# A change to a kernel

A Trainium2 kernel in raw Bass. Each change is traced through the code before it is run; then its result is given, and at the end why.

## The inputs

The reference program's inputs, by name, type and shape:

~~~text
L0_attn_x: float32 [4, 1024, 128]
L0_attn_ln1_w: float32 [128]
L0_attn_ln1_b: float32 [128]
L0_attn_ln2_w: float32 [128]
L0_attn_ln2_b: float32 [128]
L0_attn_time_decay: float32 [128]
L0_attn_time_first: float32 [128]
L0_attn_tmk: float32 [128]
L0_attn_tmv: float32 [128]
L0_attn_tmr: float32 [128]
L0_attn_att_kw: float32 [128, 128]
L0_attn_att_vw: float32 [128, 128]
L0_attn_att_rw: float32 [128, 128]
L0_attn_att_ow: float32 [128, 128]
L0_attn_f_tmk: float32 [128]
L0_attn_f_tmr: float32 [128]
L0_attn_f_kw: float32 [512, 128]
L0_attn_f_rw: float32 [128, 128]
L0_attn_f_vw: float32 [128, 512]
L0_ffn_Wr: float32 [8, 128]
L0_ffn_W1: float32 [8, 512, 128]
L0_ffn_b1: float32 [8, 512]
L0_ffn_W2: float32 [8, 128, 512]
L0_ffn_b2: float32 [8, 128]
~~~

## The kernel

This version passes the check below. Parts that the changes do not touch are left out, as marked.

~~~python
import numpy as np
import concourse.bass as bass
from concourse import mybir
from contextlib import ExitStack
P = 128
BATCH, TIME, CH = 4, 1024, 128
TOK = 512
NT = TOK // P
CHUNKS = BATCH * TIME // TOK
PAIR = TIME // TOK
EXP = 8
HID = 512
HC = HID // P
EPS = 1e-5
NEG_BIG = -1e38
MASKED = -3e38
(LN1_W, LN1_B, LN2_W, LN2_B, DECAY, FIRST, TMK, TMV, TMR, F_TMK, F_TMR) = range(11)
# ... lines 18 to 23 stand in the diff
def pair_count(e, j):
    flat = [v for row in BY_VECTOR for v in row]
    n = e * PAIRS + j
    return sum(v == flat[n] for v in flat[:n + 1])
EVENTS = dict(
    up_done=EXP * HC, y_done=EXP, k_ps=1, v_ps=1, r_ps=1, xnT_ps=1, zT_ps=1, logit_ps=1, wT_ps=1,
    o_ps=1, h2T_ps=1, fr_ps=1, fk_ps=HC, fv_ps=1, fin_ps=1,
    gelu_done=EXP * HC, k_sb=1, v_sb=1, h1_ready=1, exp_done=1, rt_ready=1, ed_ready=1, wT_sb=1,
    h2_ready=1, th_ready=1, x_hi_ready=1, act_hi=EXP * PAIRS - VECTOR_PAIRS, relu_done=HC, kk_ready=HC,
    y_taken=EXP, xsplit=1, dve_lo=VECTOR_PAIRS, stat1=1, norm1=1, mix1=1, args_ready=1, logit_sb=1, ed_arg=1, w_ready=1,
    rw_ready=1, bb_ready=1, x1_ready=1, stat2=1, norm2=1, mix2=1, fin_ready=1, out_ready=1,
    moe_added=EXP - 1, rstd1=1, rstd2=1, n2_ready=1, den_ready=1, xs_ready=1,
# ... lines 36 to 38 left out
AHEAD = dict(
    tensor=("fin_ps", "fk_ps", "fv_ps", "o_ps"), vector=("fin_ready", "mix2", "out_ready"),
    gpsimd=("moe_added",), sync=("out_stored",),
)
def build(nc, x, vec, projs, fk, fv, wr, w1, b1, w2, b2, out):
# ... lines 44 to 46 left out
    with ctx:
        def sb(name, shape, dt=f32):
            return ctx.enter_context(nc.sbuf_tensor(name, shape, dt))
# ... lines 50 to 53 left out
        proj_sb = sb("proj_sb", [P, len(PROJ), P])
        fk_sb = sb("fk_sb", [P, HID])
        fv_sb = sb("fv_sb", [P, HC, P])
# ... lines 57 to 66 left out
        xn_tok = [sb(f"xn_tok{i}", [P, NT, CH]) for i in range(2)]
        z_tok = sb("z_tok", [P, NT, CH])
        x1_tok = sb("x1_tok", [P, NT, CH])
        z2_tok = z_tok
        xs_tok = sb("xs_tok", [P, NT, CH])
        bn1, bn2 = sb("bn1", [P, NT, 6]), sb("bn2", [P, NT, 6])
        mv1, mv2 = sb("mv1", [P, NT, 2]), sb("mv2", [P, NT, 2])
        ve1, ve2 = sb("ve1", [P, NT]), sb("ve2", [P, NT])
        ra, rb, rz = sb("ra", [P, NT]), sb("rb", [P, NT]), sb("rz", [P, NT])
        r2 = sb("r2", [P, NT])
        lg = sb("lg", [P, NT, EXP])
        lg2 = sb("lg2", [P, NT, EXP])
        eq, tie = sb("eq", [P, NT, EXP]), sb("tie", [P, NT, EXP])
        eq2, tie2 = sb("eq2", [P, NT, EXP]), sb("tie2", [P, NT, EXP])
        pick1, pick2 = sb("pick1", [P, NT, EXP]), sb("pick2", [P, NT, EXP])
        m1, m2 = sb("m1", [P, NT]), sb("m2", [P, NT])
        f1, f2 = sb("f1", [P, NT]), sb("f2", [P, NT])
        gap, ed = sb("gap", [P, NT]), sb("ed", [P, NT])
        dn, g1, g2 = sb("dn", [P, NT]), sb("g1", [P, NT]), sb("g2", [P, NT])
        wa, wb = sb("wa", [P, NT, EXP]), sb("wb", [P, NT, EXP])
        w_tok = sb("w_tok", [P, NT, EXP])
        wT = sb("wT", [EXP, TOK])
        w_bc = sb("w_bc", [P, EXP, TOK])
        x_hi = [sb(f"x_hi{i}", [P, TOK], f32r) for i in range(2)]
        x_lo = [sb(f"x_lo{i}", [P, TOK], f32r) for i in range(2)]
        h1 = [sb(f"h1_{i}", [P, 1 + TOK]) for i in range(2)]
# ... lines 93 to 117 stand in the diff
        S = {name: sem(name) for name in EVENTS}
        vec_in, wr_in, late_in = sem("vec_in"), sem("wr_in"), sem("late_in")
        const_ready, dve_const, negw_ready = sem("const_ready"), sem("dve_const"), sem("negw_ready")
        wr_rounded, wr_split = sem("wr_rounded"), sem("wr_split")
        UNITS = 2 * EXP
        unit_in = [sem(f"unit_in{u}") for u in range(UNITS)]
        roundings = sem("roundings")
        unit_rounded, unit_split = sem("unit_rounded"), sem("unit_split")
        def unit_raw(u):
            return ex[:, u % 12, :] if u % 12 < 4 else w_bc[:, u - 4, :]
# ... lines 128 to 130 left out
        def until(eng, name, b, off, k):
            n = EVENTS[name]
            least = n * off + k
            ahead = n if any(name in names for names in AHEAD.values()) else 0
            if isinstance(b, int):
                if PAIR * n * b + least > 0:
                    eng.wait_ge(S[name], PAIR * n * b + least + ahead)
            else:
                assert least + ahead > 0, (name, off, k)
                eng.wait_ge(S[name], b * (PAIR * n) + (least + ahead))
# ... lines 141 to 146 stand in the diff
                count[0] += 1
# ... lines 148 to 173 stand in the diff
            return not isinstance(b, int) or 0 <= PAIR * b + off < CHUNKS
        def bcast(t):
            return t[:].rearrange("p (n o) -> p n o", o=1).to_broadcast([P, NT, EXP])
        block = ctx.enter_context(nc.Block())
        @block.sync
        def _(sp):
# ... lines 180 to 185 left out
            def spread(q, half):
                name = ("w_spread_a", "w_spread_b")[half]
                until(sp, "y_taken", 0, q - 1, EXP // 2 * (half + 1))
                es = slice(half * EXP // 2, (half + 1) * EXP // 2)
                sp.dma_start(w_bc[:, es, :], w_dram[q:q + 1, es, :].to_broadcast([P, EXP // 2, TOK]))\
                  .then_inc(S[name], 16)
            def keep_w(q):
                until(sp, "wT_sb", 0, q, 1)
                sp.dma_start(w_dram[q], wT[:]).then_inc(S["w_stored"], 16)
                until(sp, "w_stored", 0, q, 16)
            def load(q):
                until(sp, "xs_ready", 0, q - 2, 1)
                until(sp, "x_loaded", 0, q - 1, 16)
                sp.dma_start(x_tok[q % 2][:], x_t[q]).then_inc(S["x_loaded"], 16)
            def store(q):
                until(sp, "out_ready", 0, q, 1)
                sp.dma_start(out_t[q], xs_tok[:]).then_inc(S["out_stored"], 16)
# ... lines 203 to 208 left out
            load(1)
            for u in range(8, 12):
                load_unit(u)
            for u in range(12, UNITS):
                sp.wait_ge(unit_split, u - 12 + 1)
                load_unit(u)
            keep_w(0)
            sp.wait_ge(unit_split, 8)
            spread(0, 0)
            sp.wait_ge(unit_split, 12)
            spread(0, 1)
            for q in range(CHUNKS):
# ... lines 221 to 231 stand in the diff
        @block.tensor
        def _(pe):
            def split_mm(dst, w_h, w_l, a_h, a_l):
                nc.tensor.matmul(dst, w_h, a_h, start=True, stop=False)
                nc.tensor.matmul(dst, w_h, a_l, start=False, stop=False)
                return nc.tensor.matmul(dst, w_l, a_h, start=False, stop=True)
            def up(b, off, e):
                for m in range(HC):
                    i = HC * e + m
                    if i == 0:
                        until(pe, "xsplit", b, off, 1)
# ... lines 243 to 249 left out
            def down(b, off, e):
                until(pe, "y_taken", b, off, e)
                for m in range(HC):
# ... lines 253 to 258 left out
                    last = nc.tensor.matmul(Y[:], w_l, g_hi[:, e % 2, m, :], start=False, stop=(m == HC - 1))
                last.then_inc(S["y_done"], 1)
            def turn(dst, src, name):
                for n in range(NT):
                    last = nc.tensor.transpose(dst[:, n * P:(n + 1) * P], src(n), ident[:])
# ... lines 264 to 274 stand in the diff
                                    wr_hi[:], wr_lo[:])
                last.then_inc(S["logit_ps"], 1)
            def turn_w(b, off):
                until(pe, "w_ready", b, off, 1)
# ... lines 279 to 286 stand in the diff
                    up(b, off, e + 1)
                elif has(b, off + 1):
                    up(b, off + 1, 0)
                if e == 0:
                    if first:
                        pe.wait_ge(late_in, 16 * 3)
# ... lines 293 to 355 stand in the diff
            pe.wait_ge(unit_split, 1)
            up(0, 0, 0)
            pe.wait_ge(wr_split, 1)
            router(0, 0)
# ... lines 360 to 367 stand in the diff
            act.dma_start(fk_sb[:], fk).then_inc(late_in, 16)
            act.dma_start(fv_sb[:], fv).then_inc(late_in, 16)
            def gelu(b, off, e):
                def round_pair(j):
                    until(act, "gelu_done", b, off, HC * e + 2 * j + 2)
# ... lines 373 to 375 left out
                for m in range(HC):
                    i = HC * e + m
# ... lines 378 to 395 left out
            def front(b, off):
                until(act, "xnT_ps", b, off, 1)
                until(act, "up_done", b, off - 2, EXP * HC)
                nc.scalar.activation(x_hi[off % 2][:], A[2][:], ACT.Copy).then_inc(S["x_hi_ready"], 1)
                until(act, "zT_ps", b, off, 1)
                scaled(b, off, h1, A[3][:], LN1_W, LN1_B, "h1_ready", "mix1")
            def take_w(b, off):
                until(act, "wT_ps", b, off, 1)
                until(act, "w_stored", b, off - 1, 16)
                nc.scalar.activation(wT[:], A[1][0:EXP, :], ACT.Copy).then_inc(S["wT_sb"], 1)
            def slot(b, off, e):
                if e + 1 < EXP:
                    gelu(b, off, e + 1)
                elif has(b, off + 1):
                    gelu(b, off + 1, 0)
                if e == 0:
                    until(act, "k_ps", b, off, 1)
                    until(act, "rw_ready", b, off - 1, 1)
# ... lines 414 to 421 stand in the diff
                if e == 2:
# ... lines 423 to 441 stand in the diff
                            nc.scalar.activation(kk[:, j - 1, :], kk[:, j - 1, :], ACT.Square)\
                              .then_inc(S["kk_ready"], 1)
            act.wait_ge(vec_in, 16 * 3)
# ... lines 445 to 448 left out
            front(0, 0)
            gelu(0, 0, 0)
            take_w(0, 0)
            schedule(act, slot)
        @block.vector
        def _(dve):
            V = nc.vector
            step, after, restart = steps(dve, dve_step)
            def stats(src, bn, mv, ve, name):
                for n in range(NT):
                    t = step(V.bn_stats(bn[:, n, :], src[:, n, :]))
                for n in range(NT):
                    after(t - NT + 1 + n)
                    u = step(V.bn_aggr(mv[:, n, :], bn[:, n, :]))
                after(u)
                V.tensor_scalar(ve[:].rearrange("p (n o) -> p n o", o=1), mv[:, :, 1:2], EPS, None, ALU.add)\
                 .then_inc(S[name], 1)
            def normalize(dst, src, mv, r):
                for n in range(NT):
                    last = V.tensor_scalar(dst[:, n, :], src[:, n, :], mv[:, n, 0:1], r[:, n:n + 1],
                                           ALU.subtract, ALU.mult)
                return last
            def front_stats(b, off):
                until(dve, "x_loaded", b, off, 16)
                stats(x_tok[off % 2], bn1, mv1, ve1, "stat1")
            def front_norm(b, off):
                until(dve, "rstd1", b, off, 1)
                until(dve, "h2T_ps", b, off - 2, 1)
                until(dve, "zT_ps", b, off - 1, 1)
                normalize(xn_tok[off % 2], x_tok[off % 2], mv1, ra)
                normalize(z_tok, x_tok[off % 2], mv1, rz).then_inc(S["norm1"], 1)
            def split_x(b, off):
                until(dve, "x_hi_ready", b, off, 1)
                V.tensor_tensor(x_lo[off % 2][:], A[2][:], x_hi[off % 2][:].bitcast(f32), ALU.subtract)\
                 .then_inc(S["xsplit"], 1)
            def split_g(b, off, e, j):
                if not BY_VECTOR[e][j]:
                    return
                until(dve, "pool_hi", b, off, pair_count(e, j))
                part = slice(2 * j, 2 * j + 2)
                V.tensor_tensor(g_lo[:, e % 2, part, :], g_raw[:, part, :], g_hi[:, e % 2, part, :].bitcast(f32),
                                ALU.subtract).then_inc(S["dve_lo"], 1)
            def mixes(h, diff, outs, name):
                now, before = h[:, 1:1 + TOK], h[:, 0:TOK]
                after(step(V.tensor_tensor(diff[:], now, before, ALU.subtract)))
                for dst, mu in outs:
                    last = V.scalar_tensor_tensor(out=dst[:], in0=diff[:], scalar=vec_sb[:, mu:mu + 1], in1=before,
                                                  op0=ALU.mult, op1=ALU.add)
                last.then_inc(S[name], 1)
            def mix1(b, off):
# ... lines 499 to 505 stand in the diff
                after(step(V.tensor_tensor(same[:], src[:], bcast(peak), ALU.is_equal)))
                after(step(V.tensor_tensor(tie_[:], same[:], rank[:].rearrange("p (o e) -> p o e", o=1)
                                           .to_broadcast([P, NT, EXP]), ALU.mult)))
                after(step(V.tensor_reduce(out=f[:], in_=tie_[:], op=ALU.max, axis=AX.X)))
                after(step(V.tensor_tensor(pick[:], tie_[:], bcast(f), ALU.is_equal)))
            def choose(b, off):
                until(dve, "logit_ps", b, off, 1)
                V.tensor_copy(lg[:].rearrange("p n e -> p (n e)"), A[1][:, 0:NT * EXP]).then_inc(S["logit_sb"], 1)
                until(dve, "logit_sb", b, off, 1)
                first_best(lg, m1, eq, tie, f1, pick1)
                after(step(V.scalar_tensor_tensor(out=lg2[:], in0=pick1[:], scalar=MASKED, in1=lg[:],
                                                  op0=ALU.mult, op1=ALU.add)))
# ... lines 518 to 520 left out
            def weigh(b, off):
                until(dve, "ed_ready", b, off, 1)
                after(step(V.tensor_scalar(dn[:], ed[:], 1.0, None, ALU.add)))
                after(step(V.reciprocal(g1[:], dn[:])))
                t = step(V.tensor_tensor(g2[:], ed[:], g1[:], ALU.mult))
                u = step(V.tensor_tensor(wa[:], pick1[:], bcast(g1), ALU.mult))
                after(t)
                v = step(V.tensor_tensor(wb[:], pick2[:], bcast(g2), ALU.mult))
# ... lines 529 to 535 stand in the diff
                for t, start in ((pp, NEG_BIG), (aa, 0.0), (bb, 0.0)):
                    s = step(V.tensor_copy(t[:, 0:1], t[:, TOK:TOK + 1]) if off % 2 else V.memset(t[:, 0:1], start))
                after(s)
                half_step[0] = step(V.tensor_tensor_scan(
                    pp[:, 1:1 + TOK], negw[:, 0:1].to_broadcast([P, TOK]), kT[:], pp[:, 0:1], ALU.add, ALU.max))
# ... lines 541 to 548 stand in the diff
                after(m)
                V.tensor_tensor(ex[:, E1, :], before, pm[:], ALU.subtract)
                V.scalar_tensor_tensor(out=ex[:, E2, :], in0=kT[:], scalar=u, in1=pm[:],
                                       op0=ALU.add, op1=ALU.subtract).then_inc(S["args_ready"], 1)
# ... lines 553 to 559 stand in the diff
            def scan_values(b, off):
# ... lines 561 to 566 stand in the diff
                until(dve, "rt_ready", b, off, 1)
                until(dve, "n2_ready", b, off, 1)
                after(half_step[0])
                t = step(V.tensor_tensor(num[:], num[:], n2[:], ALU.add))
                until(dve, "den_ready", b, off, 1)
                step(V.reciprocal(den[:, HALVES[0]], den[:, HALVES[0]]))
                after(t)
                half_step[0] = step(V.scalar_tensor_tensor(out=num[:], in0=rt[:], scalar=1.0, in1=num[:],
                                                           op0=ALU.add, op1=ALU.mult))
            def receptance_rest(b, off):
                t = step(V.reciprocal(den[:, HALVES[1]], den[:, HALVES[1]]))
                after(t)
                V.scalar_tensor_tensor(out=rw[:], in0=num[:], scalar=0.5, in1=den[:], op0=ALU.mult, op1=ALU.mult)\
                 .then_inc(S["rw_ready"], 1)
            def take_y(b, off, e):
# ... lines 582 to 665 stand in the diff
                V.tensor_tensor(unit_part(u, w1_lo, w2_lo), unit_raw(u), unit_part(u, w1_hi, w2_hi).bitcast(f32),
                                ALU.subtract).then_inc(unit_split, 1)
            signal_ahead(dve, "vector")
            for t in (h1[0], h2[0]):
                V.memset(t[:, 0:1], 0.0).then_inc(dve_const, 1)
            front_stats(0, 0)
            dve.wait_ge(wr_rounded, 1)
            V.tensor_tensor(wr_lo[:], wr_sb[:], wr_hi[:].bitcast(f32), ALU.subtract).then_inc(wr_split, 1)
            front_norm(0, 0)
            split_unit(0)
            split_x(0, 0)
            split_unit(1)
            choose(0, 0)
# ... lines 679 to 681 left out
            weigh(0, 0)
            split_g(0, 0, 0, 0)
            split_g(0, 0, 0, 1)
# ... lines 685 to 694 stand in the diff
            schedule(dve, slot, restart)
            last = CHUNKS // PAIR - 1
            finish_gate(last, 1)
            finish_out(last, 1)
        @block.gpsimd
        def _(pool):
            G = nc.gpsimd
            step, after, restart = steps(pool, pool_step)
            def add_y(b, off, e):
# ... lines 704 to 710 stand in the diff
                until(pool, "norm1", b, off - 1, 1)
                var = mv1[:, :, 1:2].rearrange("p n o -> p (n o)")
                after(step(G.tensor_tensor(ra[:], ve1[:], neg_half[:], ALU.pow)))
                after(step(G.tensor_tensor(rb[:], ra[:], ra[:], ALU.mult)))
                after(step(G.tensor_tensor(rb[:], rb[:], var, ALU.mult)))
                after(step(G.tensor_scalar(rb[:], rb[:], EPS, None, ALU.add)))
                after(step(G.tensor_tensor(rb[:], rb[:], neg_half[:], ALU.pow)))
                G.tensor_tensor(rz[:], ra[:], rb[:], ALU.mult).then_inc(S["rstd1"], 1)
            def round_g(b, off, e, j):
                part = slice(2 * j, 2 * j + 2)
                if BY_VECTOR[e][j]:
                    until(pool, "gelu_done", b, off, HC * e + 2 * j + 2)
                    until(pool, "y_done", b, off, e - 1)
                    pool.sem_inc(roundings, 1)
                    G.tensor_scalar(g_hi[:, e % 2, part, :], g_raw[:, part, :], 1.0, 0.0, ALU.mult, ALU.add)\
                     .then_inc(S["pool_hi"], 1)
                else:
                    until(pool, "act_hi", b, off, pair_count(e, j))
                    G.tensor_tensor(g_lo[:, e % 2, part, :], g_raw[:, part, :], g_hi[:, e % 2, part, :].bitcast(f32),
                                    ALU.subtract).then_inc(S["pool_lo"], 1)
            def exp_gap(b, off):
                until(pool, "ed_arg", b, off, 1)
# ... lines 733 to 764 stand in the diff
            step(G.memset(ident[:], 0.0))
            after(step(G.memset(rank[:], 0.0)))
            G.affine_select(out=ident[:], in_=ident[:], compare_op=ALU.not_equal, fill=1.0, base=0,
                            pattern=[[-1, P]], channel_multiplier=1).then_inc(const_ready, 1)
            for e in range(EXP):
                last = G.memset(rank[:, e:e + 1], float(EXP - e))
            last.then_inc(const_ready, 1)
            pool.wait_ge(wr_in, 16)
            G.tensor_scalar(wr_hi[:], wr_sb[:], 1.0, 0.0, ALU.mult, ALU.add).then_inc(wr_rounded, 1)
            roots1(0, 0)
            for u in range(UNITS):
                if u == 4:
                    exp_gap(0, 0)
                    round_g(0, 0, 0, 0)
                    round_g(0, 0, 0, 1)
# ... lines 780 to 787 stand in the diff
           L0_attn_time_first, L0_attn_tmk, L0_attn_tmv, L0_attn_tmr, L0_attn_att_kw, L0_attn_att_vw,
           L0_attn_att_rw, L0_attn_att_ow, L0_attn_f_tmk, L0_attn_f_tmr, L0_attn_f_kw, L0_attn_f_rw,
           L0_attn_f_vw, L0_ffn_Wr, L0_ffn_W1, L0_ffn_b1, L0_ffn_W2, L0_ffn_b2):
# ... lines 791 to 795 left out
    arrays = dict(
# ... lines 797 to 803 left out
        fv=lay(a(L0_attn_f_vw).T.reshape(HC, P, CH).transpose(1, 0, 2)),
# ... lines 805 to 816 left out
~~~

## The check

Each version is built for the chip and then run in the instruction-level simulator with its race detector on. The run must end, and the outputs must be finite and agree with the reference within bounds. A version can fail by a data race, a semaphore race, a deadlock, NaN or inf, wrong values, a read of memory that it has not written, or a refusal by the build. The simulator fills memory that was never written with NaN and refuses most reads of bytes that still belong to an earlier tile.

## Change 1, to the kernel above

~~~diff
--- before.py
+++ after.py
@@ -18,6 +18,7 @@
 VECTORS = 11
 PROJ = ("k", "v", "r", "o", "fr")
 PAIRS = HC // 2
+CUT = 3
 BY_VECTOR = [[True, True], [True, True], [True, False], [True, False], [True, False], [True, False],
              [True, True], [True, True]]
 VECTOR_PAIRS = sum(map(sum, BY_VECTOR))
@@ -93,25 +94,26 @@
         h2 = [sb(f"h2_{i}", [P, 1 + TOK]) for i in range(2)]
         dif = sb("dif", [P, TOK])
         xk, xv, xr = (sb(n, [P, TOK]) for n in ("xk", "xv", "xr"))
-        xk2, xr2 = xk, xr
         kT, vT = sb("kT", [P, TOK]), sb("vT", [P, TOK])
         rt = kT
         pp, aa, bb = (sb(n, [P, 1 + TOK]) for n in ("pp", "aa", "bb"))
         ex = sb("ex", [P, 4, TOK])
         E1B, E2B, E1, E2 = range(4)
         n2, num, den, rw = (sb(n, [P, TOK]) for n in ("n2", "num", "den", "rw"))
-        e2v, th, pm, fin = rw, n2, n2, num
+        e2v, th, fin, pm = rw, n2, num, den
+        xk2, xr2 = den, rw
         kk = ex
         g_raw = sb("g_raw", [P, HC, TOK])
         g_hi, g_lo = sb("g_hi", [P, 2, HC, TOK], f32r), sb("g_lo", [P, 2, HC, TOK], f32r)
         y_w = sb("y_w", [P, 2, TOK])
-        moe = sb("moe", [P, TOK])
-        gated = dif
+        moe = sb("moe", [P, 2, TOK])
+        gated = th
         def bank(name):
             return ctx.enter_context(nc.psum_tensor(name, [P, TOK], f32))
         H = [bank(f"ps_h{i}") for i in range(3)]
         Y = bank("ps_y")
         A = [bank(f"ps_a{i}") for i in range(4)]
+        FK_BANKS = (2, 3, 1, 2)
         w_dram = nc.dram_tensor("w_scratch", [CHUNKS, EXP, TOK], f32, kind="Internal").ap()
         x_t = x.rearrange("(q n p) c -> q p n c", n=NT, p=P)
         out_t = out.rearrange("(q n p) c -> q p n c", n=NT, p=P)
@@ -141,6 +143,7 @@
         def signal_ahead(eng, which):
             for name in AHEAD[which]:
                 eng.sem_inc(S[name], EVENTS[name])
+        half_step = [0]
         def steps(eng, own):
             count = [0]
             def step(ins):
@@ -148,26 +151,28 @@
                 ins.then_inc(own, 1)
                 return count[0]
             def after(n):
-                eng.wait_ge(own, n)
+                if n:
+                    eng.wait_ge(own, n)
             def restart():
                 if count[0]:
                     eng.wait_ge(own, count[0])
                     eng.sem_clear(own)
                     count[0] = 0
+                    half_step[0] = 0
             return step, after, restart
         def schedule(eng, slot, restart=None):
-            for e in range(2):
+            for e in range(CUT):
                 slot(0, 0, e)
             if restart:
                 restart()
             with eng.Fori(0, CHUNKS // PAIR - 1) as b:
-                for off, es in ((0, range(2, EXP)), (1, range(EXP)), (2, range(2))):
+                for off, es in ((0, range(CUT, EXP)), (1, range(EXP)), (2, range(CUT))):
                     for e in es:
                         slot(b, off, e)
                 if restart:
                     restart()
             last = CHUNKS // PAIR - 1
-            for off, es in ((0, range(2, EXP)), (1, range(EXP))):
+            for off, es in ((0, range(CUT, EXP)), (1, range(EXP))):
                 for e in es:
                     slot(last, off, e)
         def has(b, off):
@@ -221,11 +226,10 @@
                 if q > 0:
                     store(q - 1)
                 if q + 1 < CHUNKS:
+                    if q + 2 < CHUNKS:
+                        load(q + 2)
                     keep_w(q + 1)
                     spread(q + 1, 0)
-                if q + 2 < CHUNKS:
-                    load(q + 2)
-                if q + 1 < CHUNKS:
                     spread(q + 1, 1)
             store(CHUNKS - 1)
             until(sp, "out_stored", 0, CHUNKS - 1, 16)
@@ -264,11 +268,12 @@
                 last.then_inc(S[name], 1)
             def front(b, off):
                 until(pe, "norm1", b, off, 1)
-                until(pe, "fin_ready", b, off - 2, 1)
+                until(pe, "relu_done", b, off - 2, HC)
                 turn(A[2], lambda n: xn_tok[off % 2][:, n, :], "xnT_ps")
                 turn(A[3], lambda n: z_tok[:, n, :], "zT_ps")
             def router(b, off):
                 until(pe, "xsplit", b, off, 1)
+                until(pe, "out_ready", b, off - 2, 1)
                 for n in range(NT):
                     cols = slice(n * P, (n + 1) * P)
                     last = split_mm(A[1][:, n * EXP:(n + 1) * EXP], x_hi[off % 2][:, cols], x_lo[off % 2][:, cols],
@@ -279,8 +284,17 @@
                 for n in range(NT):
                     last = nc.tensor.transpose(A[1][0:EXP, n * P:(n + 1) * P], w_tok[:, n, :], ident[:])
                 last.then_inc(S["wT_ps"], 1)
+            def channel_out(b, off):
+                until(pe, *(("v_sb", b, off + 1, 1) if has(b, off + 1) else ("relu_done", b, off, HC - 1)))
+                for j in range(HC):
+                    until(pe, "kk_ready", b, off, j + 1)
+                    last = nc.tensor.matmul(A[1][:], fv_sb[:, j, :], kk[:, j, :], start=(j == 0), stop=(j == HC - 1))
+                last.then_inc(S["fv_ps"], 1)
+            def finish_turn(b, off):
+                until(pe, "fin_ready", b, off, 1)
+                turn(A[1], lambda n: fin[:, n * P:(n + 1) * P], "fin_ps")
             def slot(b, off, e):
-                first = isinstance(b, int) and PAIR * b + off == 0 and e < 2
+                first = isinstance(b, int) and PAIR * b + off == 0
                 if first:
                     pe.wait_ge(unit_split, 2 * (e + 1) + 1)
                 if e + 1 < EXP:
@@ -293,63 +307,54 @@
                     until(pe, "mix1", b, off, 1)
                     until(pe, "th_ready", b, off - 1, 1)
                     nc.tensor.matmul(A[0][:], proj_sb[:, 0, :], xk[:], start=True, stop=True).then_inc(S["k_ps"], 1)
-                    until(pe, "relu_done", b, off - 1, HC)
+                    until(pe, "relu_done", b, off - 1, HC - 1)
                     nc.tensor.matmul(A[1][:], proj_sb[:, 1, :], xv[:], start=True, stop=True).then_inc(S["v_ps"], 1)
-                if e == 1 and not (isinstance(b, int) and PAIR * b + off == 0):
-                    if has(b, off + 1):
-                        until(pe, "h1_ready", b, off + 1, 1)
-                    until(pe, "fin_ready", b, off - 1, 1)
-                    turn(A[3], lambda n: fin[:, n * P:(n + 1) * P], "fin_ps")
-                if e == 4:
-                    until(pe, "rw_ready", b, off, 1)
-                    if has(b, off + 1):
-                        until(pe, "xsplit", b, off + 1, 1)
-                    for n in range(NT):
-                        last = nc.tensor.matmul(A[2][:, n * P:(n + 1) * P], rw[:, n * P:(n + 1) * P], proj_sb[:, 3, :],
-                                                start=True, stop=True)
-                    last.then_inc(S["o_ps"], 1)
-                if e == 5:
+                if e == 2 and not first:
+                    finish_turn(b, off - 1)
+                if e == 6:
                     until(pe, "norm2", b, off, 1)
-                    until(pe, "out_ready", b, off - 1, 1)
+                    until(pe, *(("h1_ready", b, off + 1, 1) if has(b, off + 1)
+                                else ("relu_done", b, off - 1, HC)))
                     turn(A[3], lambda n: z2_tok[:, n, :], "h2T_ps")
+                if e == 7:
+                    until(pe, "mix2", b, off, 1)
+                    until(pe, "x1_ready", b, off, 1)
+                    nc.tensor.matmul(A[0][:], proj_sb[:, 4, :], xr2[:], start=True, stop=True).then_inc(S["fr_ps"], 1)
+                    for j in range(HC):
+                        if j == 0:
+                            until(pe, *(("xsplit", b, off + 1, 1) if has(b, off + 1)
+                                        else ("relu_done", b, off - 1, HC)))
+                        if j == 1:
+                            until(pe, "h2_ready", b, off, 1)
+                        if j == 2:
+                            until(pe, *(("wT_sb", b, off + 1, 1) if has(b, off + 1)
+                                        else ("out_ready", b, off - 1, 1)))
+                        if j == 3:
+                            until(pe, "relu_done", b, off, 1)
+                        nc.tensor.matmul(A[FK_BANKS[j]][:], fk_sb[:, j * P:(j + 1) * P], xk2[:],
+                                         start=True, stop=True).then_inc(S["fk_ps"], 1)
                 if first:
                     pe.wait_ge(unit_split, 2 * e + 2)
                 down(b, off, e)
-                if first and e == 1:
-                    pe.wait_ge(unit_split, UNITS)
-                if e == 0 and has(b, off + 1):
-                    front(b, off + 1)
+                if e == 0 and not first:
+                    channel_out(b, off - 1)
                 if e == 1:
                     until(pe, "k_sb", b, off, 1)
                     nc.tensor.matmul(A[0][:], proj_sb[:, 2, :], xr[:], start=True, stop=True).then_inc(S["r_ps"], 1)
                     if has(b, off + 1):
-                        until(pe, "v_sb", b, off, 1)
-                        router(b, off + 1)
+                        front(b, off + 1)
                 if e == 3 and has(b, off + 1):
+                    router(b, off + 1)
+                if e == 4:
+                    until(pe, "rw_ready", b, off, 1)
+                    for n in range(NT):
+                        last = nc.tensor.matmul(A[0][:, n * P:(n + 1) * P], rw[:, n * P:(n + 1) * P], proj_sb[:, 3, :],
+                                                start=True, stop=True)
+                    last.then_inc(S["o_ps"], 1)
+                if e == 6 and has(b, off + 1):
                     turn_w(b, off + 1)
-                if e == 6:
-                    until(pe, "mix2", b, off, 1)
-                    until(pe, "rt_ready", b, off, 1)
-                    nc.tensor.matmul(A[0][:], proj_sb[:, 4, :], xr2[:], start=True, stop=True).then_inc(S["fr_ps"], 1)
-                    for j in range(HC):
-                        if j == 0 and has(b, off + 1):
-                            until(pe, "wT_sb", b, off + 1, 1)
-                        if j == 0 and not has(b, off + 1):
-                            until(pe, "v_sb", b, off, 1)
-                        if j == 1:
-                            until(pe, "x1_ready", b, off, 1)
-                        if j == 2:
-                            until(pe, "h2_ready", b, off, 1)
-                        if j == 3:
-                            until(pe, "relu_done", b, off, 1)
-                        nc.tensor.matmul(A[(1, 2, 3, 1)[j]][:], fk_sb[:, j * P:(j + 1) * P], xk2[:],
-                                         start=True, stop=True).then_inc(S["fk_ps"], 1)
-                if e == 7:
-                    until(pe, "relu_done", b, off, 2)
-                    for j in range(HC):
-                        until(pe, "kk_ready", b, off, j + 1)
-                        last = nc.tensor.matmul(A[2][:], fv_sb[:, j, :], kk[:, j, :], start=(j == 0), stop=(j == HC - 1))
-                    last.then_inc(S["fv_ps"], 1)
+                if first and e == CUT - 1:
+                    pe.wait_ge(unit_split, UNITS)
             signal_ahead(pe, "tensor")
             pe.wait_ge(const_ready, 2)
             front(0, 0)
@@ -360,8 +365,8 @@
             turn_w(0, 0)
             schedule(pe, slot)
             last = CHUNKS // PAIR - 1
-            until(pe, "fin_ready", last, 1, 1)
-            turn(A[3], lambda n: fin[:, n * P:(n + 1) * P], "fin_ps")
+            channel_out(last, 1)
+            finish_turn(last, 1)
         @block.scalar
         def _(act):
             act.dma_start(proj_sb[:], projs).then_inc(late_in, 16)
@@ -414,8 +419,6 @@
                     nc.scalar.activation(kT[:], A[0][:], ACT.Copy).then_inc(S["k_sb"], 1)
                     until(act, "v_ps", b, off, 1)
                     nc.scalar.activation(vT[:], A[1][:], ACT.Copy).then_inc(S["v_sb"], 1)
-                    if has(b, off + 1):
-                        front(b, off + 1)
                 if e == 1:
                     until(act, "args_ready", b, off, 1)
                     nc.scalar.activation(ex[:], ex[:], ACT.Exp).then_inc(S["exp_done"], 1)
@@ -423,19 +426,21 @@
                     until(act, "r_ps", b, off, 1)
                     until(act, "args_ready", b, off, 1)
                     nc.scalar.activation(rt[:], A[0][:], ACT.Tanh, scale=0.5).then_inc(S["rt_ready"], 1)
-                if e == 3 and has(b, off + 1):
-                    take_w(b, off + 1)
-                if e == 5:
+                    if has(b, off + 1):
+                        front(b, off + 1)
+                if e == 6:
                     until(act, "h2T_ps", b, off, 1)
                     scaled(b, off, h2, A[3][:], LN2_W, LN2_B, "h2_ready", "mix2")
-                if e == 6:
+                if e == 7:
+                    if has(b, off + 1):
+                        take_w(b, off + 1)
                     until(act, "fr_ps", b, off, 1)
                     nc.scalar.activation(th[:], A[0][:], ACT.Tanh, scale=0.5).then_inc(S["th_ready"], 1)
                     until(act, "fv_ps", b, off - 1, 1)
                     for j in range(HC + 1):
                         if j < HC:
                             until(act, "fk_ps", b, off, j + 1)
-                            nc.scalar.activation(kk[:, j, :], A[(1, 2, 3, 1)[j]][:], ACT.Relu)\
+                            nc.scalar.activation(kk[:, j, :], A[FK_BANKS[j]][:], ACT.Relu)\
                               .then_inc(S["relu_done"], 1)
                         if j > 0:
                             until(act, "relu_done", b, off, j)
@@ -499,7 +504,6 @@
                 until(dve, "h1_ready", b, off, 1)
                 until(dve, "r_ps", b, off - 1, 1)
                 until(dve, "mix2", b, off - 1, 1)
-                until(dve, "fk_ps", b, off - 1, HC)
                 mixes(h1[off % 2], dif, ((xk, TMK), (xv, TMV), (xr, TMR)), "mix1")
             def first_best(src, peak, same, tie_, f, pick):
                 after(step(V.tensor_reduce(out=peak[:], in_=src[:], op=ALU.max, axis=AX.X)))
@@ -529,7 +533,6 @@
                 after(v)
                 until(dve, "wT_ps", b, off - 1, 1)
                 V.tensor_tensor(w_tok[:], wa[:], wb[:], ALU.add).then_inc(S["w_ready"], 1)
-            half_step = [0]
             def state_max(b, off):
                 until(dve, "k_sb", b, off, 1)
                 until(dve, "rw_ready", b, off - 1, 1)
@@ -541,8 +544,10 @@
             def state_args(b, off):
                 before, now = pp[:, 0:TOK], pp[:, 1:1 + TOK]
                 u = vec_sb[:, FIRST:FIRST + 1]
+                until(dve, "fk_ps", b, off - 1, HC)
                 after(half_step[0])
                 m = step(V.scalar_tensor_tensor(out=pm[:], in0=kT[:], scalar=u, in1=before, op0=ALU.add, op1=ALU.max))
+                until(dve, "fv_ps", b, off - 1, 1)
                 V.scalar_tensor_tensor(out=ex[:, E1B, :], in0=before, scalar=negw[:, 0:1], in1=now,
                                        op0=ALU.add, op1=ALU.subtract)
                 V.tensor_tensor(ex[:, E2B, :], kT[:], now, ALU.subtract)
@@ -553,7 +558,7 @@
             def scan_weights(b, off):
                 until(dve, "exp_done", b, off, 1)
                 until(dve, "v_sb", b, off, 1)
-                until(dve, "o_ps", b, off - 1, 1)
+                until(dve, "fr_ps", b, off - 1, 1)
                 V.tensor_tensor_scan(bb[:, 1:1 + TOK], ex[:, E1B, :], ex[:, E2B, :], bb[:, 0:1],
                                      ALU.mult, ALU.add).then_inc(S["bb_ready"], 1)
                 half_step[0] = step(V.tensor_tensor(e2v[:], ex[:, E2B, :], vT[:], ALU.mult))
@@ -561,6 +566,7 @@
                 after(half_step[0])
                 after(step(V.tensor_tensor_scan(aa[:, 1:1 + TOK], ex[:, E1B, :], e2v[:], aa[:, 0:1],
                                                 ALU.mult, ALU.add)))
+                until(dve, "fin_ps", b, off - 1, 1)
                 half_step[0] = step(V.tensor_tensor(num[:], ex[:, E1, :], aa[:, 0:TOK], ALU.mult))
             HALVES = (slice(0, TOK // 2), slice(TOK // 2, TOK))
             def receptance(b, off):
@@ -582,84 +588,82 @@
                 if e % (EXP // 2) == 0:
                     until(dve, ("w_spread_a", "w_spread_b")[e // (EXP // 2)], b, off, 16)
                 if e == 0:
-                    until(dve, "fin_ready", b, off - 1, 1)
+                    until(dve, "fin_ready", b, off - 2, 1)
                 until(dve, "y_done", b, off, e + 1)
                 if e == 2:
                     until(dve, "moe_added", b, off - 1, EXP - 1)
                 if e >= 3:
                     until(dve, "moe_added", b, off, e - 2)
-                dst = moe[:] if e == 0 else y_w[:, e % 2, :]
+                dst = moe[:, off % 2, :] if e == 0 else y_w[:, e % 2, :]
                 V.scalar_tensor_tensor(out=dst, in0=Y[:], scalar=b2_sb[:, e:e + 1], in1=w_bc[:, e, :],
                                        op0=ALU.add, op1=ALU.mult).then_inc(S["y_taken"], 1)
             def finish_gate(b, off):
                 until(dve, "fv_ps", b, off, 1)
                 until(dve, "th_ready", b, off, 1)
-                until(dve, *(("mix1", b, off + 1, 1) if has(b, off + 1) else ("mix2", b, off, 1)))
-                after(step(V.scalar_tensor_tensor(out=gated[:], in0=th[:], scalar=1.0, in1=A[2][:],
+                after(step(V.scalar_tensor_tensor(out=gated[:], in0=th[:], scalar=1.0, in1=A[1][:],
                                                   op0=ALU.add, op1=ALU.mult)))
                 until(dve, "moe_added", b, off, EXP - 1)
-                until(dve, "fin_ps", b, off - 1, 1)
-                V.scalar_tensor_tensor(out=fin[:], in0=gated[:], scalar=0.5, in1=moe[:],
+                until(dve, "rw_ready", b, off, 1)
+                V.scalar_tensor_tensor(out=fin[:], in0=gated[:], scalar=0.5, in1=moe[:, off % 2, :],
                                        op0=ALU.mult, op1=ALU.add).then_inc(S["fin_ready"], 1)
             def finish_out(b, off):
                 until(dve, "fin_ps", b, off, 1)
                 until(dve, "xs_ready", b, off, 1)
-                V.tensor_tensor(xs_tok[:].rearrange("p n c -> p (n c)"), A[3][:],
+                V.tensor_tensor(xs_tok[:].rearrange("p n c -> p (n c)"), A[1][:],
                                 xs_tok[:].rearrange("p n c -> p (n c)"), ALU.add).then_inc(S["out_ready"], 1)
             def slot(b, off, e):
                 first = isinstance(b, int) and PAIR * b + off == 0
                 ahead = has(b, off + 1)
                 nxt = (b, off, e + 1) if e + 1 < EXP else (b, off + 1, 0) if ahead else None
-                if e == 0 and not first:
-                    finish_gate(b, off - 1)
+                if e == 0 and ahead:
+                    front_stats(b, off + 1)
                 if e == 1:
-                    if ahead:
-                        split_x(b, off + 1)
                     state_args(b, off)
-                if e == 2:
-                    scan_weights(b, off)
                 if e == 3:
-                    if ahead:
-                        weigh(b, off + 1)
                     receptance(b, off)
-                if e == 6:
-                    until(dve, "h2_ready", b, off, 1)
-                    until(dve, "r_ps", b, off, 1)
-                    until(dve, "fin_ready", b, off - 1, 1)
-                    mixes(h2[off % 2], dif, ((xr2, F_TMR), (xk2, F_TMK)), "mix2")
+                if e == 4:
+                    receptance_rest(b, off)
+                if e == 5:
+                    until(dve, "o_ps", b, off, 1)
+                    V.tensor_tensor(x1_tok[:].rearrange("p n c -> p (n c)"), A[0][:],
+                                    xn_tok[off % 2][:].rearrange("p n c -> p (n c)"), ALU.add).then_inc(S["x1_ready"], 1)
+                    until(dve, "x1_ready", b, off, 1)
+                    stats(x1_tok, bn2, mv2, ve2, "stat2")
+                if e == 6 and ahead:
+                    weigh(b, off + 1)
                 if e == 7 and ahead:
                     mix1(b, off + 1)
                 if nxt:
                     split_g(*nxt, 0)
+                if e == 2 and not first:
+                    finish_out(b, off - 1)
+                if e == 3 and ahead:
+                    split_x(b, off + 1)
+                if nxt:
+                    split_g(*nxt, 1)
                 if e == 0:
                     state_max(b, off)
+                    if ahead:
+                        front_norm(b, off + 1)
                 if e == 1 and not first:
-                    finish_out(b, off - 1)
+                    finish_gate(b, off - 1)
                 if e == 2:
+                    scan_weights(b, off)
                     scan_values(b, off)
-                    if ahead:
-                        choose(b, off + 1)
                 if e == 3:
-                    receptance_rest(b, off)
-                if e == 4:
-                    until(dve, "o_ps", b, off, 1)
-                    V.tensor_tensor(x1_tok[:].rearrange("p n c -> p (n c)"), A[2][:],
-                                    xn_tok[off % 2][:].rearrange("p n c -> p (n c)"), ALU.add).then_inc(S["x1_ready"], 1)
-                    until(dve, "x1_ready", b, off, 1)
-                    stats(x1_tok, bn2, mv2, ve2, "stat2")
-                if e == 5 and has(b, off + 2):
-                    front_stats(b, off + 2)
-                if e == 7 and has(b, off + 2):
-                    front_norm(b, off + 2)
-                if nxt:
-                    split_g(*nxt, 1)
-                if e == 2 and ahead:
+                    pass
+                if e == 4 and ahead:
+                    choose(b, off + 1)
                     choose_second(b, off + 1)
-                if e == 4:
+                if e == 5:
                     until(dve, "rstd2", b, off, 1)
                     if ahead:
                         until(dve, "zT_ps", b, off + 1, 1)
                     normalize(z2_tok, x1_tok, mv2, r2).then_inc(S["norm2"], 1)
+                if e == 6:
+                    until(dve, "h2_ready", b, off, 1)
+                    until(dve, "mix1", b, off, 1)
+                    mixes(h2[off % 2], dif, ((xr2, F_TMR), (xk2, F_TMK)), "mix2")
                 take_y(b, off, e)
             def split_unit(u):
                 dve.wait_ge(unit_rounded, u + 1)
@@ -685,10 +689,8 @@
             for u in range(4, 8):
                 split_unit(u)
             mix1(0, 0)
-            front_stats(0, 1)
             for u in range(8, 12):
                 split_unit(u)
-            front_norm(0, 1)
             for u in range(12, UNITS):
                 split_unit(u)
             dve.wait_ge(negw_ready, 1)
@@ -704,7 +706,8 @@
                 until(pool, "y_taken", b, off, e + 1)
                 if e > 1:
                     until(pool, "moe_added", b, off, e - 1)
-                G.tensor_tensor(moe[:], moe[:], y_w[:, e % 2, :], ALU.add)\
+                acc = moe[:, off % 2, :]
+                G.tensor_tensor(acc, acc, y_w[:, e % 2, :], ALU.add)\
                  .then_inc(S["moe_added"], 1)
             def roots1(b, off):
                 until(pool, "stat1", b, off, 1)
@@ -733,32 +736,32 @@
                 G.tensor_tensor(ed[:], euler[:], gap[:], ALU.pow).then_inc(S["ed_ready"], 1)
             def slot(b, off, e):
                 nxt = (b, off, e + 1) if e + 1 < EXP else (b, off + 1, 0) if has(b, off + 1) else None
+                if nxt:
+                    round_g(*nxt, 0)
                 if e >= 2:
                     add_y(b, off, e - 1)
                 elif e == 0 and not (isinstance(b, int) and PAIR * b + off == 0):
                     add_y(b, off - 1, EXP - 1)
-                if e == 2:
-                    until(pool, "exp_done", b, off, 1)
-                    until(pool, "v_sb", b, off, 1)
-                    G.tensor_tensor(n2[:], ex[:, E2, :], vT[:], ALU.mult).then_inc(S["n2_ready"], 1)
-                if nxt:
-                    round_g(*nxt, 0)
-                if e == 2:
+                if e == 3:
                     until(pool, "bb_ready", b, off, 1)
                     after(step(G.tensor_tensor(den[:], ex[:, E1, :], bb[:, 0:TOK], ALU.mult)))
                     G.tensor_tensor(den[:], den[:], ex[:, E2, :], ALU.add).then_inc(S["den_ready"], 1)
                 if nxt:
                     round_g(*nxt, 1)
-                if e == 2 and has(b, off + 1):
+                if e == 0 and has(b, off + 1):
+                    roots1(b, off + 1)
+                if e == 2:
+                    until(pool, "exp_done", b, off, 1)
+                    until(pool, "v_sb", b, off, 1)
+                    until(pool, "fin_ready", b, off - 1, 1)
+                    G.tensor_tensor(n2[:], ex[:, E2, :], vT[:], ALU.mult).then_inc(S["n2_ready"], 1)
+                if e == 4 and has(b, off + 1):
                     exp_gap(b, off + 1)
-                if e == 4:
+                if e == 5:
                     until(pool, "stat2", b, off, 1)
                     G.tensor_tensor(r2[:], ve2[:], neg_half[:], ALU.pow).then_inc(S["rstd2"], 1)
-                if e == 5:
                     until(pool, "out_stored", b, off - 1, 16)
                     G.tensor_tensor(xs_tok[:], x_tok[off % 2][:], x1_tok[:], ALU.add).then_inc(S["xs_ready"], 1)
-                if e == 6 and has(b, off + 2):
-                    roots1(b, off + 2)
             signal_ahead(pool, "gpsimd")
             step(G.memset(neg_half[:], -0.5))
             step(G.memset(euler[:], float(np.e)))
@@ -780,8 +783,6 @@
                 pool.wait_ge(unit_in[u], 16)
                 G.tensor_scalar(unit_part(u, w1_hi, w2_hi), unit_raw(u), 1.0, 0.0, ALU.mult, ALU.add)\
                  .then_inc(unit_rounded, 1)
-                if u == 9:
-                    roots1(0, 1)
             schedule(pool, slot, restart)
             add_y(CHUNKS // PAIR - 1, 1, EXP - 1)
 def kernel(L0_attn_x, L0_attn_ln1_w, L0_attn_ln1_b, L0_attn_ln2_w, L0_attn_ln2_b, L0_attn_time_decay,
~~~

### Trace

1. Hunks in order.
- `CUT = 3` replaces the literal 2 in `schedule`.
- Aliases: `pm` and `xk2` become `den`, `xr2` becomes `rw`, `gated` becomes `th` (which is `n2`). `moe` gets two halves. `FK_BANKS` is 2, 3, 1, 2.
- `half_step` moves to build level, `restart` zeroes it, and `after(0)` is skipped.
- Sync: `load(q + 2)` moves ahead of `keep_w(q + 1)`.
- PE: `channel_out` and `finish_turn` use A[1], `o_ps` uses A[0], and front, router, turn_w and fk/fr change slots.
- ACT: front moves to slot 2, h2 to 6, take_w to 7.
- DVE: stats, norm, gate, scans, choose, weigh and mix2 are reordered. The preamble loses chunk 1's front.
- Pool: round_g goes ahead of add_y; den, n2, exp_gap, xs and roots1 move.

2. Schedule bounds. Slots (0,0,0..2) run first. The loop body for b = 0..2 runs off 0 e 3..7, off 1 e 0..7, off 2 e 0..2. The tail is b = 3, off 0 e 3..7, then off 1. Each of 8 chunks gets 8 slots. `first` without `e < 2` is true only for the three integer slots of chunk 0. Their waits include unit_split 3, 5, 7, then `UNITS`.

3. Can a symbolic wait break the assertion `least + ahead > 0`? The low cases are router(off+1) at off 0 (`out_ready` at -1, least 0, ahead 1), ACT `fv_ps` and `mix2` at off 0 (each least 0, ahead 1), `take_y` with `fin_ready` at off 1 - 2 = -1 (ahead 1), and `out_stored` at -1 (ahead 16). Each is positive. `fr_ps`, `relu_done` and `rw_ready` at off - 1 are used only in e 0..2, where off is 1 or 2 inside the loop.

4. Step counter. `scan_values` at e 2 sets `half_step`, then `restart` waits for the whole count, clears, and stores 0. `receptance` at e 3 skips `after(0)`, and the full wait has already covered the num write. Off 1 in the body has no restart between e 2 and e 3, so its wait uses a live number. The Pool's restart also zeroes the list, but the vector program has its numbers by then if the blocks are traced in the printed order.

5. A[0], chunk q: k after `th_ready` q-1; r after `k_sb`; o after `rw_ready`, for which DVE waited on `rt_ready`; fr after `x1_ready`, DVE's read of o; next k after `th_ready`. Every reader precedes the next writer.

6. A[1]: v after `relu_done` 3 of q-1 (j = 2 is the bank-1 read); fv of q-1 after `v_sb` q; the gate reads it and signals `fin_ready`; `finish_turn` waits on that; `finish_out` signals `out_ready`; the router for q+1 waits on `out_ready` q-1; the w transpose needs `w_ready`, after DVE's logit copy; fk j = 2 needs `wT_sb` q+1. Does chunk 0 lose protection, since the removed `until(pe, "v_sb", b, off, 1)` stood before the router and the new wait there meets only the advance count? Router 1 also waits `xsplit` 1. DVE does `split_x` at slot 3, after `until(dve, "v_sb", b, off, 1)` in scan_weights at slot 2. That closes it.

7. A[2], A[3]: front(q+1) waits for all four relus of q-1, covering banks 2, 3 and the second use of 2. h2T waits `h1_ready` q+1, the reader of zT. fk j = 0 waits `xsplit` q+1, covering both readers of xnT; j = 1 waits `h2_ready`; j = 3 reuses bank 2 after relu 1. In chunk 7 there is no front, and the alternatives name `relu_done` and `out_ready` of chunk 6. `channel_out(last, 1)` waits relu 3.

8. `den`: pm is written after `fk_ps` q-1, all four. Pool writes den after `bb_ready`, which follows DVE's pm reads. mix2 writes xk2 at slot 6, after receptance_rest has read den and `o_ps` has passed. `rw`: e2v waits `fr_ps` q-1; mix2's xr2 follows `o_ps`, waited at slot 5.

9. `n2`: Pool waits `fin_ready` q-1, the last read of gated. ACT writes th after `fr_ps`, which needs `x1_ready`, so DVE's num + n2 is past. `num`: the gate writes fin after `rw_ready`; scan_values waits `fin_ps` q-1 before overwriting.

10. `ex`: state_args waits `fv_ps` q-1 before writing E1B, and that follows every Square through `kk_ready`. relu q follows `fr_ps`, hence mix2, hence `den_ready`, so Pool's reads of E1 and E2 are over. `dif` is now touched only by the mixes, tied by the `mix1` and `mix2` waits. xk, xv, xr are rewritten after `r_ps`.

11. `moe`: take_y 0 of q writes half q % 2 after `fin_ready` q-2. off = 2 gives half 0, matching the next even chunk. Is y_w[1] at e = 1 safe from Pool's add of e = 7 of q-1? finish_gate(q-1) stands earlier in slot 1 and waits `moe_added` 7 of q-1.

12. Front. xn_tok and z_tok for q+1 are written after `h2T_ps` q-1 and `zT_ps` q. z2 is written after `zT_ps` q+1. x1_tok's former reader, the xs add, was waited on through `xs_ready` in finish_out. roots1(1) now runs in slot 0 of chunk 0, after that slot's front_stats(1). Chunk 1's stats, roots and norm are each issued once.

13. Deadlock, slots 0 to 3. DVE slot 0 needs `rstd1`; Pool gives it after round_g of e = 1, which needs up 1, first in PE's slot. Slot 1's gate needs fv, issued after down 0 in PE slot 0. PE slot 2 needs `fin_ready` from DVE slot 1; DVE's finish_out needs that turn, and its split of (3,0) needs up 3, issued before it. `den_ready` comes in Pool slot 3 after round_g(4,0), which needs up 4 and down 2, and after take_y 2. Neither depends on DVE slot 3.

14. Slots 4 to 7. o needs receptance_rest, first in DVE slot 4. choose needs the router, issued after down 3. stat2 then r2 then norm2 feeds h2T in slot 6; weigh uses exp_gap of Pool slot 4 and precedes turn_w. ACT slot 7 takes wT before fr; PE fk j = 2 waits for that wT, and `up(b, off + 1, 0)` was issued before it, so gelu ahead of take_w can finish. The only fv that relu waits for is that of q-1.

15. Sync. store(q-1) waits `out_ready` from DVE slot 2; load(q+2) waits `xs_ready` q from Pool slot 5, whose `out_stored` q-1 comes from the preceding store. keep_w(q+1) follows at slot 7 and the second spread after take_y 7. No cycle appears.

16. Operands: DVE instructions read one PSUM input each, Pool touches SBUF only, and the added bytes are 2 KiB per partition; the total cannot be formed from the printed lines. The bodies of `up`, `gelu` and `scaled` are partly left out, so their g_raw and h1 waits are not visible.

17. Weighing: no printed line leaves an open race or cycle. The riskiest new access is the router's write to A[1] in chunk 0, closed by `until(pe, "xsplit", b, off, 1)` through DVE's `v_sb` wait. The forecast is a pass, with the residue in unseen waits.

Verdict before the run: it passes the check (chance of passing: 82 in 100).

### Result

The version passed the check.

## Why change 1 passed

A near version failed with a data race:

~~~text
PsumBankConflict: PSUM bank conflict (core 0): Activation READ(ps_a1) and the earlier PE WRITE(ps_a1) both use PSUM bank 5, partitions 0-31, and nothing orders them: the earlier instruction is PE instruction #1913 and engine Activation is only synchronized with PE instructions through #1899.
Prior Instruction I-1701 :  PE Matmult wait:S[kk_ready]>=29 out=[dt.float32@ps_a1_set:[[512, 128], [1, 512]]] in=[dt.float32@ex_set:[[2048, 128], [1, 512]], dt.float32@fv_sb_set:[[512, 128], [1, 128]]] start_tensor_calc=True stop_tensor_calc=False tile_size=(128, 128) tile_position=(0, 0) 
[cut]
~~~

From that version to this one:

~~~diff
--- before.py
+++ after.py
@@ -286,6 +286,5 @@
                 last.then_inc(S["wT_ps"], 1)
             def channel_out(b, off):
-                if has(b, off + 1):
-                    until(pe, "v_sb", b, off + 1, 1)
+                until(pe, *(("v_sb", b, off + 1, 1) if has(b, off + 1) else ("relu_done", b, off, HC - 1)))
                 for j in range(HC):
                     until(pe, "kk_ready", b, off, j + 1)
~~~

The easiest place to break is `channel_out`, which accumulates into A[1]. `FK_BANKS = (2, 3, 1, 2)` puts the third fk product there too, and ACT's Relu for j = 2 must read it first.

ACT issues Relu 0, Relu 1, Square 0, then Relu 2. The first `kk_ready` therefore shows only that Relu 0 and 1 are past, not the A[1] read.

For chunks 0 to 6, `v_sb` of the next chunk covers it: the v matmul waits for `relu_done` 3, and ACT's copy follows. For chunk 7, `has(3, 2)` is false. The near version then skipped its wait entirely, so the first fv matmul had only `kk_ready` at 24 + 5 = 29, the value in the message. The message names that PE write of ps_a1 against an Activation read of ps_a1; that the read is Relu 2 is likely, as its text does not print it.

The present alternative `("relu_done", b, off, HC - 1)` waits for 24 + 4 + 3 = 31, three relus of chunk 7. The deciding rule, from the message and the PSUM page, is that two engines on one bank and quadrant must be ordered.

The trace in hindsight. The forecast was right. Steps 6 and 7 decide it: v after relu 3 for inner chunks, and "`channel_out(last, 1)` waits relu 3" for the last, though without the Square-before-Relu-2 order that makes the wait necessary. Step 17 ranked a different A[1] access, the chunk 0 router, as riskiest.

Step 3 is false in "used only in e 0..2": `relu_done` at off - 1 also stands in PE slots 6 and 7. It is taken there only for the last chunk, where b is the integer 3, so the assertion is not reached and the conclusion holds. Step 1 is false in listing xs among the Pool work that moves: the xs add stays in slot 5, and it is r2 that moves, from slot 4 to slot 5; no later step rests on this.

Step 16 left the bodies of `up`, `gelu` and `scaled`, and the space total, open; the pass settles them for the simulator and build. A chip run: not run.

To carry over. When a PSUM bank is reused and the ordering wait exists only if a next chunk does, trace the last chunk separately. Check whether the remaining semaphore proves the read of that very bank or only an earlier instruction on the reading engine.
